# A change to a kernel

A Trainium2 kernel in raw Bass. Each change is traced through the code before it is run; then its result is given, and at the end why.

## The inputs

The reference program's inputs, by name, type and shape:

~~~text
x: float32 [8, 256, 512]
ctx_2048: float32 [8, 256, 512]
L0_xattn_Wq: float32 [512, 512]
L0_xattn_bq: float32 [512]
L0_xattn_Wkv: float32 [512, 1024]
L0_xattn_bkv: float32 [1024]
L0_xattn_Wp: float32 [512, 512]
L0_xattn_bp: float32 [512]
L0_ffn_w_gating: float32 [2, 512, 2048]
L0_ffn_w_linear: float32 [2048, 512]
~~~

## The kernel

This version passes the check below. Parts that the changes do not touch are left out, as marked.

~~~python
import concourse.bass as bass
from concourse import mybir
from contextlib import ExitStack
import math
FP32 = mybir.dt.float32
BF16 = mybir.dt.bfloat16
FP16 = mybir.dt.float16
FP8 = mybir.dt.float8e4
U8 = mybir.dt.uint8
U16 = mybir.dt.uint16
ALU = mybir.AluOpType
ACT = mybir.ActivationFunctionType
AX_X = mybir.AxisListType.X
P = 128
T = 2048
D = 512
H = 16
HD = D // H
NT = T // P
DC = D // P
F = 2048
BANK = 512
PARTS = 3
GROUP = 4
NG = H // GROUP
RING = 6
UNITS = T // BANK
PBUF = 4
HB = H // 2
ROUND = 12582912.0
LN255 = math.log(255.0)
SCALE = float(1.0 / math.sqrt(HD))
EPS = 1e-5
E4M3_SHIFT = float(2 ** 20)
E4M3_LEAST = 24576.0
def wait(eng, sem, value):
    if isinstance(value, int) and value <= 0:
        return
    eng.wait_ge(sem, value)
def carry(eng, passed):
    eng.sem_inc(passed, 1)
def projections(nc, x2, c2, A_Wq, A_bq, A_Wkv, A_bkv, keep):
    k3T, vint, vsum, vscale, qint, stats, ident, identb = keep
    ctx = ExitStack()
    with ctx:
        sb = lambda name, shape, dt: ctx.enter_context(nc.sbuf_tensor(name, shape, dt))
        pb = lambda name: ctx.enter_context(nc.psum_tensor(name, [P, BANK], FP32))
        sem = lambda name: ctx.enter_context(nc.semaphore(name))
# ... lines 49 to 79 left out
        ps_kT = [ctx.enter_context(nc.psum_tensor(f"ps_kT{i}", [P, HB, P], BF16)) for i in range(2)]
        k_cols = k3T[:, :, :].rearrange("p h (c r e) -> p h c r e", r=P, e=2)
        s_wkv, s_wq, s_bias = sem("wkv_in"), sem("wq_in"), sem("biases_in")
        s_ctx = [sem(f"ctx_in{i}") for i in range(2)]
        s_x = [sem(f"x_in{i}") for i in range(2)]
# ... lines 85 to 101 left out
        s_stat, s_qkept, s_passed = sem("q_stats"), sem("q_scale_kept"), sem("passed")
        with nc.Block() as block:
# ... lines 104 to 123 left out
            def _(pool):
                nc.gpsimd.memset(ident[:, :], 0.0).then_inc(s_ident0, 1)
                pool.wait_ge(s_ident0, 1)
                nc.gpsimd.affine_select(out=ident[:, :], in_=ident[:, :], compare_op=ALU.not_equal, fill=1.0,
                                        base=0, pattern=[[-1, P]], channel_multiplier=1).then_inc(s_ident, 1)
                pool.wait_ge(s_ident, 1)
                nc.gpsimd.tensor_copy(identb[:, :], ident[:, :]).then_inc(s_identb, 1)
                nc.gpsimd.memset(ones[:, :], 1.0).then_inc(s_ones, 1)
            @block.scalar
            def _(act):
                act.dma_start(Wkv[:, :, :], A_Wkv.rearrange("(c p) n -> p c n", p=P)).then_inc(s_wkv, 16)
                act.dma_start(bk[:, :], A_bkv[0:D].partition_broadcast(P)).then_inc(s_bias, 16)
                act.dma_start(bv[:, :], A_bkv[D:2 * D].partition_broadcast(P)).then_inc(s_bias, 16)
                act.dma_start(bq[:, :], A_bq.partition_broadcast(P)).then_inc(s_bias, 16)
                def k_columns(i, n, p):
                    c = i if p == 0 else i - 1
                    for b in range(2):
                        act.wait_ge(s_kT_ps, n * 2 + b + 1)
                        out = k_cols[0:PARTS * HD, b * HB:(b + 1) * HB, bass.ds(c, 1), :, p]
                        nc.scalar.copy(out.rearrange("p h c r -> p h (c r)"), ps_kT[b][0:PARTS * HD, :, :]).then_inc(s_k3T, 1)
# ... lines 144 to 170 left out
                def k_transposes(n, p):
                    pe.wait_ge(s_klo, n + 1)
                    for b in range(2):
                        wait(pe, s_k3T, n * 2 - 1 + b)
                        for h in range(HB):
                            last = nc.tensor.transpose(ps_kT[b][0:PARTS * HD, h, :],
                                                       krep[:, p, b * HB + h, :, :].rearrange("t a d -> t (a d)"), identb[:, :])
                        last.then_inc(s_kT_ps, 1)
                def q_product(n, p):
                    pe.wait_ge(s_xT, n + 1)
                    wait(pe, s_qf, n)
                    for c in range(DC):
                        last = nc.tensor.matmul(ps_q[:, :], xT[:, p, c, :], Wq[:, c, :],
                                                start=(c == 0), stop=(c == DC - 1))
                    last.then_inc(s_q_ps, 1)
# ... lines 186 to 230 left out
            def _(dve):
                dve.wait_ge(s_bias, 48)
                nc.vector.tensor_scalar(bq[:, :], bq[:, :], SCALE, None, ALU.mult).then_inc(s_bq, 1)
                dve.wait_ge(s_bq, 1)
                def q_quantise(n, p):
                    qflat = qf[:, :, :].rearrange("p h d -> p (h d)")
                    dve.wait_ge(s_q_ps, n + 1)
                    nc.vector.scalar_tensor_tensor(out=qflat, in0=ps_q[:, :], scalar=SCALE, in1=bq[:, :],
                                                   op0=ALU.mult, op1=ALU.add).then_inc(s_qf, 1)
                    dve.wait_ge(s_qf, n + 1)
                    nc.vector.tensor_reduce(qmax[:, :], qf[:, :, :], axis=AX_X, op=ALU.max,
                                            apply_absolute_value=True).then_inc(s_qmax, 1)
                    dve.wait_ge(s_qmax, n + 1)
                    nc.vector.tensor_scalar(qscale[:, :], qmax[:, :], 1.0 / 127.0, 1e-8, ALU.mult, ALU.max).then_inc(s_qscale, 1)
                    dve.wait_ge(s_qscale, n + 1)
                    nc.vector.reciprocal(qrecip[:, :], qscale[:, :]).then_inc(s_qrecip, 1)
# ... lines 247 to 251 left out
                    nc.vector.tensor_scalar(qint[:, bass.ds(n * D, D)], qflat, ROUND, -ROUND,
                                            ALU.add, ALU.add).then_inc(s_qint, 1)
                    dve.wait_ge(s_qint, n + 1)
                    dve.wait_ge(s_qkept, n + 1)
                def body(i, n, p):
# ... lines 257 to 261 left out
                    dve.wait_ge(s_mv, n + 1)
                    nc.vector.tensor_scalar(mv[:, 1:2], mv[:, 1:2], EPS, None, ALU.add).then_inc(s_var, 1)
                    dve.wait_ge(s_std, n + 1)
                    nc.vector.reciprocal(rstd[:, :], std[:, :]).then_inc(s_rstd, 1)
# ... lines 266 to 273 left out
                    wait(dve, s_klo, n)
                    nc.vector.tensor_tensor(kflat, ps_k[:, :], bk[:, :], ALU.add).then_inc(s_kf, 1)
                    dve.wait_ge(s_kf, n + 1)
                    nc.vector.tensor_reduce(kmax[:, :], kf[:, :, :], axis=AX_X, op=ALU.max,
                                            apply_absolute_value=True).then_inc(s_kmax, 1)
                    dve.wait_ge(s_kmax, n + 1)
                    nc.vector.tensor_scalar(kscale[:, :], kmax[:, :], 1.0 / 127.0, 1e-8, ALU.mult, ALU.max).then_inc(s_kscale, 1)
                    dve.wait_ge(s_kscale, n + 1)
                    nc.vector.reciprocal(krecip[:, :], kscale[:, :]).then_inc(s_krecip, 1)
# ... lines 283 to 285 left out
                    dve.wait_ge(s_kdiv, n + 1)
                    nc.vector.tensor_scalar(kflat, kflat, ROUND, -ROUND, ALU.add, ALU.add).then_inc(s_kround, 1)
                    dve.wait_ge(s_kround, n + 1)
                    nc.vector.tensor_tensor(kf[:, :, :], kf[:, :, :], kscale[:, :].unsqueeze(2).broadcast_to([P, H, HD]),
                                            ALU.mult).then_inc(s_kval, 1)
                    dve.wait_ge(s_v_ps, n + 1)
                    nc.vector.tensor_tensor(Vf[:, bass.ds(n, 1), :].rearrange("p a d -> p (a d)"), ps_v[:, :],
                                            bv[:, :], ALU.add).then_inc(s_vf, 1)
                    dve.wait_ge(s_khi, n + 1)
                    nc.vector.tensor_tensor(kf[:, :, :], kf[:, :, :], krep[:, p, :, 0, :], ALU.subtract).then_inc(s_krest, 1)
# ... lines 296 to 312 left out
                nc.vector.tensor_reduce(vm4[:, :], ps_ctxT[:, :].rearrange("p (c t) -> p c t", c=DC),
                                        axis=AX_X, op=ALU.max).then_inc(s_vm4, 1)
                dve.wait_ge(s_vm4, 1)
                nc.vector.tensor_scalar(vscale[:, :], vm4[:, :], 1.0 / 127.0, 1e-8, ALU.mult, ALU.max).then_inc(s_vs, 1)
                dve.wait_ge(s_vs, 1)
                nc.vector.reciprocal(vr4[:, :], vscale[:, :]).then_inc(s_vr, 1)
# ... lines 319 to 321 left out
                dve.wait_ge(s_vrow, 1)
                nc.vector.tensor_tensor(Vf[:, :, :], Vf[:, :, :], ps_xT[:, :].unsqueeze(1).broadcast_to([P, NT, D]),
                                        ALU.mult).then_inc(s_vdiv, 1)
                dve.wait_ge(s_vdiv, 1)
                nc.vector.tensor_scalar(vint[:, :, :], Vf[:, :, :], ROUND, -ROUND, ALU.add, ALU.add).then_inc(s_vint, 1)
                dve.wait_ge(s_vint, 1)
                v4 = vint[:, :, :].rearrange("p (b a) d -> p b a d", a=4)
                nc.vector.tensor_tensor(vsum[:, :, :], v4[:, :, 0, :], v4[:, :, 1, :], ALU.add).then_inc(s_vpair, 1)
                dve.wait_ge(s_vpair, 1)
                nc.vector.tensor_tensor(vsum[:, :, :], vsum[:, :, :], v4[:, :, 2, :], ALU.add).then_inc(s_vpair, 1)
                dve.wait_ge(s_vpair, 2)
                nc.vector.tensor_tensor(vsum[:, :, :], vsum[:, :, :], v4[:, :, 3, :], ALU.add).then_inc(s_vsum, 1)
                dve.wait_ge(s_vsum, 1)
def attention(nc, x2, A_Wp, A_bp, A_wg, A_wl, x1_d, wg_d, wl_d, keep, x1_mv):
    k3T, vint, vsum, vscale, qint, stats, ident, identb = keep
    WG = 2 * D * F // P // NT
    WL = F * D // P // NT
    WC = WG + WL
# ... lines 340 to 344 left out
    with ctx:
        sb = lambda name, shape, dt: ctx.enter_context(nc.sbuf_tensor(name, shape, dt))
        sem = lambda name: ctx.enter_context(nc.semaphore(name))
        prob = sb("prob", [P, PBUF, T], U8)
        probT = sb("probT", [P, 2, NT, GROUP, P], FP16)
        qrep = sb("qrep", [P, H, PARTS, HD], BF16)
        q3T = sb("q3T", [P, H, P], BF16)
        Wp = sb("Wp", [P, DC, D], FP32)
        bp = sb("bp", [P, D], FP32)
        xres = sb("xres", [P, D], FP32)
        x1 = sb("x1", [P, D], FP32)
        attn = sb("attn", [P, DC, P], FP32)
        attnT = sb("attnT", [P, DC, P], FP32)
        rsum = sb("rsum", [P, H, HD], FP32)
        minus = sb("minus", [P, P], FP16)
        qs_act = sb("qs_act", [P, H], FP32)
        qs_dve = sb("qs_dve", [P, 2, H], FP32)
        max2 = sb("max2", [P, 2, 2], FP32)
        junk2 = sb("junk2", [P, 2, 2], FP32)
        bias = sb("bias", [P, 4], FP32)
        halves = sb("halves", [P, H, 2], FP32)
        total = sb("total", [P, H], FP32)
        rtotal = sb("rtotal", [P, H], FP32)
        bn = sb("bn2", [P, 6], FP32)
        mv = sb("mv2", [P, 2], FP32)
        w_neg = sb("w_neg", [P, WC], FP32)
        w_in = sb("w_in", [P, WC], FP32)
        w_sig = sb("w_sig", [P, WC], FP32)
        w_out = sb("w_out", [P, WC], BF16)
        ps = ctx.enter_context(nc.psum_tensor("scores", [P, RING * BANK], FP32))
        pm = ctx.enter_context(nc.psum_tensor("misc", [P, BANK], FP32))
        pt = ctx.enter_context(nc.psum_tensor("transposed", [P, NT // 2, P], BF16))
        pq = pm[:, :].bitcast(BF16).rearrange("p (h t) -> p h t", h=HB)
        pairs = prob[:, :, :].rearrange("p b k -> p (b k)").bitcast(BF16).rearrange("p (b c r) -> p b c r", b=PBUF, r=P)
        words = probT[:, :, :, :, :].rearrange("p g k j q -> p (g k j q)").bitcast(U16).rearrange(
            "p (g c e j q) -> p g c e j q", g=2, e=2, j=GROUP, q=P)
        s_scores = sem("scores_ready")
        s_max, s_bias = sem("half_max"), sem("bias_ready")
        s_exp = sem("exp_written")
        s_pT, s_probT = sem("prob_transposed_in_psum"), sem("prob_words_ready")
        s_qrep, s_qT, s_q3T = sem("q_repeated"), sem("q_transposed_in_psum"), sem("q_transposed")
        s_qsa, s_qsd = sem("q_scales_act"), sem("q_scales_dve")
        s_pv, s_attn = sem("pv_in_psum"), sem("attn_copied")
        s_total, s_rtotal, s_rsum = sem("softmax_sums"), sem("softmax_recips"), sem("recips_spread")
        s_R, s_attnT = sem("recip_rows_in_psum"), sem("attn_normalised")
        s_proj, s_x1 = sem("projection_in_psum"), sem("x1_ready")
        s_xres, s_xb, s_x1out = sem("x_in_again"), sem("x_biased"), sem("x1_stored")
        s_bn, s_mv, s_kept = sem("bn2_done"), sem("mean_var2"), sem("moments_kept")
        s_wabs = sem("w_abs")
        s_win, s_wsig, s_wsum, s_wr, s_wout = (sem("w_loaded"), sem("w_sigma"), sem("w_summed"),
                                               sem("w_rounded"), sem("w_stored"))
        s_Wp, s_bp, s_const, s_passed = sem("Wp_in"), sem("bp_in"), sem("constants"), sem("passed_b")
        def tile_loop(eng, body):
            body(0, True)
            with eng.Fori(1, NT) as t:
                body(t, False)
        def bank_free(unit):
            if unit >= RING:
                return 0, (unit - RING) // 2 + 1
            before = max(v for v in range(H * UNITS) if v % RING == unit % RING)
            return 1, before // 2 + 1
        with nc.Block() as block:
            @block.sync
            def _(sp):
                sp.dma_start(Wp[:, :, :], A_Wp.rearrange("(c p) n -> p c n", p=P)).then_inc(s_Wp, 16)
                sp.dma_start(bp[:, :], A_bp.partition_broadcast(P)).then_inc(s_bp, 16)
                def body(t, first):
                    if not first:
                        sp.wait_ge(s_x1, t)
                        carry(sp, s_passed)
                    sp.dma_start(xres[:, :], x2[bass.ds(t * P, P), :]).then_inc(s_xres, 16)
                tile_loop(sp, body)
            @block.gpsimd
            def _(pool):
                nc.gpsimd.memset(minus[:, :], -1024.0).then_inc(s_const, 1)
                def q_repeat(t):
                    src = qint[:, bass.ds(t * D, D)].rearrange("p (h d) -> p h d", h=H)
                    nc.gpsimd.tensor_copy(qrep[:, :, :, :], src.unsqueeze(2).broadcast_to([P, H, PARTS, HD])).then_inc(s_qrep, 1)
                q_repeat(0)
                pool.wait_ge(s_bp, 16)
                def spread(t):
                    pool.wait_ge(s_rtotal, t * NG + NG)
                    carry(pool, s_passed)
                    nc.gpsimd.tensor_copy(rsum[:, :, :], rtotal[:, :].unsqueeze(2).broadcast_to([P, H, HD])).then_inc(s_rsum, 1)
                    pool.wait_ge(s_xres, 16 * (t + 1))
                    nc.gpsimd.tensor_tensor(xres[:, :], xres[:, :], bp[:, :], ALU.add).then_inc(s_xb, 1)
                def store(t):
                    pool.wait_ge(s_x1, t + 1)
                    pool.dma_start(x1_d[bass.ds(t * P, P), :], x1[:, :]).then_inc(s_x1out, 16)
                    pool.wait_ge(s_x1out, (t + 1) * 16)
                def body(t, first):
                    wait(pool, s_wsum, t)
                    pool.dma_start(w_in[:, 0:WG], wg_flat[bass.ds(t, 1), :, :].rearrange("a p c -> p (a c)")).then_inc(s_win, 16)
                    pool.dma_start(w_in[:, WG:WC], wl_flat[bass.ds(t, 1), :, :].rearrange("a p c -> p (a c)")).then_inc(s_win, 16)
                    pool.wait_ge(s_qT, t * 2 + 2)
                    carry(pool, s_passed)
                    q_repeat(t + 1)
                    if not first:
                        spread(t - 1)
                    pool.wait_ge(s_win, t * 32 + 32)
                    carry(pool, s_passed)
                    nc.gpsimd.tensor_scalar(w_sig[:, :], w_in[:, :], E4M3_SHIFT, 0.0, ALU.mult, ALU.max).then_inc(s_wabs, 1)
                    nc.gpsimd.tensor_scalar(w_neg[:, :], w_in[:, :], -E4M3_SHIFT, 0.0, ALU.mult, ALU.max).then_inc(s_wabs, 1)
                    pool.wait_ge(s_wabs, t * 3 + 2)
                    nc.gpsimd.tensor_tensor(w_sig[:, :], w_sig[:, :], w_neg[:, :], ALU.add).then_inc(s_wabs, 1)
                    pool.wait_ge(s_wabs, t * 3 + 3)
                    carry(pool, s_passed)
                    nc.gpsimd.tensor_scalar(w_sig[:, :], w_sig[:, :], E4M3_LEAST, None, ALU.max).then_inc(s_wsig, 1)
                    pool.wait_ge(s_wsig, t + 1)
                    nc.gpsimd.tensor_tensor(w_in[:, :], w_in[:, :], w_sig[:, :], ALU.add).then_inc(s_wsum, 1)
                    pool.wait_ge(s_wsum, t + 1)
                    wait(pool, s_wout, t * 32)
# ... lines 457 to 459 left out
                    pool.dma_start(wld_flat[bass.ds(t, 1), :, :].rearrange("a p c -> p (a c)"), w_out[:, WG:WC]).then_inc(s_wout, 16)
                    if not first:
                        store(t - 1)
                tile_loop(pool, body)
                spread(NT - 1)
                store(NT - 1)
                pool.wait_ge(s_x1out, 16 * NT)
                pool.wait_ge(s_wout, 32 * NT)
            @block.tensor
            def _(pe):
                def pv_part(t, g, c):
                    if c == 0:
                        pe.wait_ge(s_probT, t * H + (g + 1) * GROUP)
                    nc.tensor.matmul(pm[:, 0:P], vsum[:, c, g * P:(g + 1) * P], minus[:, :], start=(c == 0), stop=False,
                                     skip_group_check=True)
                    for kb in range(4 * c, 4 * c + 4):
                        for j in range(GROUP):
                            last = nc.tensor.matmul(pm[j * HD:(j + 1) * HD, 0:P],
                                                    vint[:, kb, g * P + j * HD:g * P + (j + 1) * HD],
                                                    probT[:, g % 2, kb, j, :], start=False,
                                                    stop=(kb == NT - 1), skip_group_check=True)
                    if c == 3:
                        last.then_inc(s_pv, 1)
                def recip_rows(t):
                    pe.wait_ge(s_rsum, t + 1)
                    pe.wait_ge(s_attn, t * NG + NG)
                    for g in range(NG):
                        last = nc.tensor.matmul(pm[:, g * P:(g + 1) * P],
                                                rsum[:, g * GROUP:(g + 1) * GROUP, :].rearrange("p h d -> p (h d)"),
                                                ident[:, :], start=True, stop=True)
                    last.then_inc(s_R, 1)
                def project(t, c):
                    if c == 0:
                        pe.wait_ge(s_attnT, t + 1)
                    last = nc.tensor.matmul(pm[:, :], attnT[:, c, :], Wp[:, c, :], start=(c == 0), stop=(c == DC - 1),
                                            skip_group_check=True)
                    if c == DC - 1:
                        last.then_inc(s_proj, 1)
                def q_transposes(t, b):
                    pe.wait_ge(s_qrep, t + 1)
                    for h in range(HB):
                        last = nc.tensor.transpose(pq[0:PARTS * HD, h, :],
                                                   qrep[:, b * HB + h, :, :].rearrange("t a d -> t (a d)"), identb[:, :])
                    last.then_inc(s_qT, 1)
                def prob_transposes(t, h):
                    pe.wait_ge(s_exp, t * (2 * H) + 2 * (h + 1))
                    wait(pe, s_probT, t * H + h)
                    for c in range(NT // 2):
                        last = nc.tensor.transpose(pt[:, c, :], pairs[:, h % PBUF, c, :], identb[:, :])
                    last.then_inc(s_pT, 1)
                def jobs(h, t, first):
                    if h == 0:
                        if not first:
                            pe.wait_ge(s_attn, t * NG - 1)
                        q_transposes(t, 1)
                    if not first:
                        if h in (2, 3):
                            if h == 2:
                                pe.wait_ge(s_q3T, t * 2 + 2)
                            pv_part(t - 1, 3, 2 * h - 4)
                            pv_part(t - 1, 3, 2 * h - 3)
                        if h == 5:
                            recip_rows(t - 1)
                        if h in (8, 9):
                            if h == 8:
                                pe.wait_ge(s_attn, t * NG + 1)
                            project(t - 1, 2 * h - 16)
                            project(t - 1, 2 * h - 15)
                    for g, at in ((0, 6), (1, 10), (2, 14)):
                        if h in (at, at + 1):
                            if h == at and g == 0:
                                if first:
                                    pe.wait_ge(s_q3T, 2)
                                else:
                                    pe.wait_ge(s_attnT, t)
                            if h == at and g == 1:
                                if first:
                                    pe.wait_ge(s_attn, 1)
                                else:
                                    pe.wait_ge(s_x1, t)
                            if h == at and g == 2:
                                pe.wait_ge(s_q3T, t * 2 + 3)
                            pv_part(t, g, 2 * (h - at))
                            pv_part(t, g, 2 * (h - at) + 1)
                    if h == 12:
                        pe.wait_ge(s_attn, t * NG + 2)
                        q_transposes(t + 1, 0)
                def body(t, first):
                    for h in range(H):
                        if h % HB == 0:
                            pe.wait_ge(s_q3T, t * 2 + h // HB + 1)
                        for u in range(UNITS):
                            unit = h * UNITS + u
                            back, halves_done = bank_free(unit)
                            if not (first and back):
                                pe.wait_ge(s_exp, (t - back) * (2 * H) + halves_done)
                            b = unit % RING
                            nc.tensor.matmul(ps[:, b * BANK:(b + 1) * BANK], q3T[0:PARTS * HD, h, :],
                                             k3T[0:PARTS * HD, h, u * BANK:(u + 1) * BANK],
                                             start=True, stop=True).then_inc(s_scores, 1)
                            if u == 1:
                                if h >= 2:
                                    prob_transposes(t, h - 2)
                                elif not first:
                                    prob_transposes(t - 1, H + h - 2)
                        jobs(h, t, first)
                pe.wait_ge(s_const, 1)
                pe.wait_ge(s_Wp, 16)
                q_transposes(0, 0)
                tile_loop(pe, body)
                last = NT - 1
                prob_transposes(last, H - 2)
                prob_transposes(last, H - 1)
                pe.wait_ge(s_attn, last * NG + 3)
                for c in range(4):
                    pv_part(last, 3, c)
                recip_rows(last)
# ... lines 577 to 579 left out
            def _(dve):
                def totals(t, g):
                    hs = slice(g * GROUP, (g + 1) * GROUP)
                    dve.wait_ge(s_exp, t * (2 * H) + 2 * GROUP * (g + 1))
                    if g == 0:
                        wait(dve, s_rsum, t)
                    nc.vector.tensor_tensor(total[:, hs], halves[:, hs, 0], halves[:, hs, 1], ALU.add).then_inc(s_total, 1)
                    dve.wait_ge(s_total, t * NG + g + 1)
                    nc.vector.reciprocal(rtotal[:, hs], total[:, hs]).then_inc(s_rtotal, 1)
                def split_words(t, h):
                    g, j = h // GROUP, h % GROUP
                    dve.wait_ge(s_pT, t * H + h + 1)
                    wait(dve, s_pv, t * NG + g - 1)
                    src = pt[:, :, :].rearrange("p c q -> p (c q)").bitcast(U16).rearrange("p (c q) -> p c q", q=P)
                    nc.vector.tensor_scalar(words[:, g % 2, :, 0, j, :], src, 0xFF, 0x6400,
                                            ALU.bitwise_and, ALU.bitwise_or)
                    nc.vector.tensor_scalar(words[:, g % 2, :, 1, j, :], src, 8, 0x6400,
                                            ALU.logical_shift_right, ALU.bitwise_or).then_inc(s_probT, 1)
                def normalise(t):
                    dve.wait_ge(s_R, t + 1)
                    nc.vector.tensor_tensor(attnT[:, :, :], attn[:, :, :], pm[:, :].rearrange("p (c t) -> p c t", c=DC),
                                            ALU.mult).then_inc(s_attnT, 1)
                def residual(t):
                    dve.wait_ge(s_proj, t + 1)
                    dve.wait_ge(s_xb, t + 1)
                    nc.vector.tensor_tensor(x1[:, :], pm[:, :], xres[:, :], ALU.add).then_inc(s_x1, 1)
                    dve.wait_ge(s_x1, t + 1)
                    nc.vector.bn_stats(bn[:, :], x1[:, :]).then_inc(s_bn, 1)
                def moments(t):
                    dve.wait_ge(s_bn, t + 1)
                    carry(dve, s_passed)
                    nc.vector.bn_aggr(mv[:, :], bn[:, :]).then_inc(s_mv, 1)
                    dve.wait_ge(s_mv, t + 1)
                    nc.vector.tensor_copy(x1_mv[:, bass.ds(t, 1), :].rearrange("p a m -> p (a m)"), mv[:, :]).then_inc(s_kept, 1)
                def body(t, first):
                    wait(dve, s_bias, t * H)
                    nc.vector.tensor_copy(qs_dve[:, :, :], stats[:, bass.ds(t, 1), 1:3, :].rearrange("p a s h -> p (a s) h")).then_inc(s_qsd, 1)
                    for h in range(H):
                        for half in range(2):
                            unit = h * UNITS + 2 * half
                            b = unit % RING
                            dve.wait_ge(s_scores, t * (H * UNITS) + unit + 2)
                            nc.vector.tensor_reduce(max2[:, h % 2, half:half + 1], ps[:, b * BANK:(b + 2) * BANK],
                                                    axis=AX_X, op=ALU.max).then_inc(s_max, 1)
                            if half == 0:
                                if h >= 2:
                                    split_words(t, h - 2)
                                elif not first:
                                    split_words(t - 1, H + h - 2)
                        if h == 0:
                            dve.wait_ge(s_qsd, t + 1)
                        dve.wait_ge(s_max, t * (2 * H) + 2 * (h + 1))
                        back = t * (2 * H) + 2 * (h - 3)
                        wait(dve, s_exp, back)
                        carry(dve, s_passed)
                        nc.vector.tensor_tensor_reduce(out=junk2[:, h % 2, :], in0=max2[:, h % 2, :],
                                                       in1=qs_dve[:, 1, h:h + 1].broadcast_to([P, 2]),
                                                       scale=qs_dve[:, 0, h:h + 1], scalar=3.0e38, op0=ALU.add, op1=ALU.min,
                                                       accum_out=bias[:, h % 4:h % 4 + 1]).then_inc(s_bias, 1)
                        if not first:
                            if h == 2:
                                totals(t - 1, 3)
                            if h == 5:
                                normalise(t - 1)
                            if h == 9:
                                residual(t - 1)
                            if h == 10:
                                moments(t - 1)
                        if h in (6, 10, 14):
                            totals(t, (h - 6) // 4)
                tile_loop(dve, body)
                last = NT - 1
                split_words(last, H - 2)
                split_words(last, H - 1)
                totals(last, 3)
                normalise(last)
                residual(last)
                moments(last)
                dve.wait_ge(s_kept, NT)
            @block.scalar
            def _(act):
                def q_columns(t, b):
                    act.wait_ge(s_qT, t * 2 + b + 1)
                    nc.scalar.copy(q3T[0:PARTS * HD, b * HB:(b + 1) * HB, :], pq[0:PARTS * HD, :, :]).then_inc(s_q3T, 1)
                def scaled(t, g):
                    act.wait_ge(s_pv, t * NG + g + 1)
                    if g == 0:
                        wait(act, s_attnT, t)
                    nc.scalar.activation(attn[:, g, :], pm[:, 0:P], ACT.Copy, scale=vscale[:, g:g + 1]).then_inc(s_attn, 1)
                def body(t, first):
                    wait(act, s_exp, t * (2 * H))
                    nc.scalar.copy(qs_act[:, :], stats[:, bass.ds(t, 1), 0, :].rearrange("p a h -> p (a h)")).then_inc(s_qsa, 1)
                    act.wait_ge(s_qsa, t + 1)
                    for h in range(H):
                        act.wait_ge(s_bias, t * H + h + 1)
                        wait(act, s_pT, t * H + h - PBUF + 1)
                        if h % GROUP == 0:
                            wait(act, s_total, (t - 1) * NG + h // GROUP + 1)
                        for half in range(2):
                            b = (h * UNITS + 2 * half) % RING
                            nc.scalar.activation(prob[:, h % PBUF, half * 2 * BANK:(half + 1) * 2 * BANK],
                                                 ps[:, b * BANK:(b + 2) * BANK], ACT.Exp,
                                                 bias=bias[:, h % 4:h % 4 + 1], scale=qs_act[:, h:h + 1],
                                                 accum_out=halves[:, h, half:half + 1]).then_inc(s_exp, 1)
                        if not first and h == 3:
                            scaled(t - 1, 3)
                        if h in (7, 11, 15):
                            scaled(t, (h - 7) // 4)
                        if h == 0:
                            q_columns(t, 1)
                        if h == 12:
                            q_columns(t + 1, 0)
                q_columns(0, 0)
                tile_loop(act, body)
                scaled(NT - 1, 3)
def ffn(nc, x1_d, wg_d, wl_d, out2, x1_mv, identb):
    TC = BANK
    NC = T // TC
    TT = TC // P
    HT = F // P
    PIECES = HT // 2
    LAG = 3
    ctx = ExitStack()
    with ctx:
        sb = lambda name, shape, dt: ctx.enter_context(nc.sbuf_tensor(name, shape, dt))
        pb = lambda name: ctx.enter_context(nc.psum_tensor(name, [P, BANK], FP32))
        sem = lambda name: ctx.enter_context(nc.semaphore(name))
# ... lines 707 to 726 left out
        y_ps = [ps_o[i][:, 0:D // 2].bitcast(BF16).rearrange("p (c t) -> p c t", c=DC) for i in range(TT)]
        s_w = [sem(f"weights_in{i}") for i in range(PIECES)]
        s_yT_ps, s_yT = sem("y_transposed_in_psum"), sem("y_transposed")
        s_x1 = [sem(f"x1_in{i}") for i in range(NC)]
# ... lines 731 to 737 left out
        with nc.Block() as block:
            def store(sp, c):
                sp.wait_ge(s_of, TT * (c + 1))
                sp.dma_start(out2[c * TC:(c + 1) * TC, :].rearrange("(a p) d -> p a d", p=P), of[:, :, :]).then_inc(s_store, 16)
            @block.sync
            def _(sp):
                for c in range(NC):
                    sp.dma_start(x1[:, c * TT:(c + 1) * TT, :],
                                 x1_d[c * TC:(c + 1) * TC, :].rearrange("(a p) d -> p a d", p=P)).then_inc(s_x1[c], 16)
                for c in range(NC - 1):
                    store(sp, c)
                store(sp, NC - 1)
                sp.wait_ge(s_store, 16 * NC)
            @block.scalar
            def _(act):
# ... lines 753 to 761 left out
                for t in range(NT):
                    act.wait_ge(s_yT_ps, t + 1)
                    nc.scalar.copy(yT[:, :, t * P:(t + 1) * P], y_ps[t % 4]).then_inc(s_yT, 1)
                def body(c, first):
                    for h in range(HT):
                        n = c * HT + h
# ... lines 768 to 782 left out
            def _(dve):
                nc.vector.tensor_scalar(x1_mv[:, :, 1], x1_mv[:, :, 1], EPS, None, ALU.add).then_inc(s_var, 1)
                dve.wait_ge(s_std, 1)
                nc.vector.reciprocal(rstd[:, :], std[:, :]).then_inc(s_rstd, 1)
                dve.wait_ge(s_rstd, 1)
                for t in range(NT):
# ... lines 789 to 795 left out
                    nc.vector.tensor_copy(y16[:, t % 2, :], y8[:, t % 2, :]).then_inc(s_y16, 1)
                def body(c, first, par=None):
                    for h in range(HT):
                        n = c * HT + h
# ... lines 800 to 807 left out
                        nc.vector.tensor_scalar(sig[:, b, :], act_b[:, b, :], -E4M3_SHIFT, E4M3_LEAST,
                                                ALU.mult, ALU.max).then_inc(s_sig, 1)
                        dve.wait_ge(s_sig, 2 * n + 1)
                        nc.vector.scalar_tensor_tensor(out=sig[:, b, :], in0=act_b[:, b, :], scalar=E4M3_SHIFT,
                                                       in1=sig[:, b, :], op0=ALU.mult, op1=ALU.max).then_inc(s_sig, 1)
                        dve.wait_ge(s_sig, 2 * n + 2)
                        nc.vector.tensor_tensor(summed[:, b, :], act_b[:, b, :], sig[:, b, :], ALU.add).then_inc(s_sum, 1)
                    for a in range(TT):
                        dve.wait_ge(s_ob, c * TT + a + 1)
                        if a == 0:
                            wait(dve, s_store, c * 16)
                        nc.vector.tensor_tensor(of[:, a, :], ob[:, a, :], x1[:, c * TT + a, :], ALU.add).then_inc(s_of, 1)
                for c in range(NC):
                    body(c, c == 0, c % 2)
            @block.gpsimd
            def _(pool):
                def body(c, first):
                    for h in range(HT):
                        n = c * HT + h
                        pool.wait_ge(s_sum, n + 1)
                        wait(pool, s_lin, n - 3)
                        nc.gpsimd.tensor_tensor(hid[:, h % 4, :], summed[:, h % 2, :], sig[:, h % 2, :], ALU.subtract).then_inc(s_hid, 1)
                body(0, True)
                for c in range(1, NC):
                    body(c, False)
            @block.tensor
            def _(pe):
                def linear(c, h):
# ... lines 836 to 845 left out
                    else:
                        pe.wait_ge(s_o, (c + 1) * TT)
                        pe.sem_inc(s_lin, 1)
                def body(c, first):
                    for h in range(HT):
                        n = c * HT + h
# ... lines 852 to 878 left out
def build(nc, A_x, A_ctx, A_Wq, A_bq, A_Wkv, A_bkv, A_Wp, A_bp, A_wg, A_wl, out):
# ... lines 880 to 882 left out
    x1_d = nc.dram_tensor("x1_scratch", (T, D), FP32, kind="Internal").ap()
    wg_d = nc.dram_tensor("wg_scratch", (2, D, F), BF16, kind="Internal").ap()
    wl_d = nc.dram_tensor("wl_scratch", (F, D), BF16, kind="Internal").ap()
    with nc.sbuf_tensor("x1_mv", [P, NT, 2], FP32) as x1_mv, nc.sbuf_tensor("identb", [P, P], BF16) as identb:
      ctx = ExitStack()
      with ctx:
        sb = lambda name, shape, dt: ctx.enter_context(nc.sbuf_tensor(name, shape, dt))
# ... lines 890 to 899 left out
        s_pad = ctx.enter_context(nc.semaphore("pad_cleared"))
        with nc.Block() as block:
            @block.vector
            def _(dve):
                nc.vector.memset(keep[4][:, NT * D:], 0.0).then_inc(s_pad, 1)
                dve.wait_ge(s_pad, 1)
# ... lines 906 to 908 left out
_INS = ['x', 'ctx_2048', 'L0_xattn_Wq', 'L0_xattn_bq', 'L0_xattn_Wkv', 'L0_xattn_bkv', 'L0_xattn_Wp', 'L0_xattn_bp',
        'L0_ffn_w_gating', 'L0_ffn_w_linear']
def kernel(**inputs):
# ... lines 912 to 917 left out
    for name in _INS:
        a = _np.ascontiguousarray(inputs[name])
        arrays[f"in_{name}_dram"] = a
        args.append(nc.dram_tensor(f"in_{name}_dram", a.shape, _mybir.dt.from_np(a.dtype), kind="ExternalInput").ap())
    args.append(nc.dram_tensor("out_0_dram", (8, 256, 512), _mybir.dt.float32, kind="ExternalOutput").ap())
# ... lines 923 to 926 left out
~~~

## The check

Each version is built for the chip and then run in the instruction-level simulator with its race detector on. The run must end, and the outputs must be finite and agree with the reference within bounds. A version can fail by a data race, a semaphore race, a deadlock, NaN or inf, wrong values, a read of memory that it has not written, or a refusal by the build. The simulator fills memory that was never written with NaN and refuses most reads of bytes that still belong to an earlier tile.

## Change 1, to the kernel above

~~~diff
--- before.py
+++ after.py
@@ -25,8 +25,10 @@
 NG = H // GROUP
 RING = 6
 UNITS = T // BANK
+PIECES = ((0, 2), (2, 1), (3, 1))
 PBUF = 4
 HB = H // 2
+SHARED = tuple(h for h in range(H) if h % 4 != 3)
 ROUND = 12582912.0
 LN255 = math.log(255.0)
 SCALE = float(1.0 / math.sqrt(HD))
@@ -359,8 +361,8 @@
         minus = sb("minus", [P, P], FP16)
         qs_act = sb("qs_act", [P, H], FP32)
         qs_dve = sb("qs_dve", [P, 2, H], FP32)
-        max2 = sb("max2", [P, 2, 2], FP32)
-        junk2 = sb("junk2", [P, 2, 2], FP32)
+        max3 = sb("max3", [P, 2, len(PIECES)], FP32)
+        junk3 = sb("junk3", [P, 2, len(PIECES)], FP32)
         bias = sb("bias", [P, 4], FP32)
         halves = sb("halves", [P, H, 2], FP32)
         total = sb("total", [P, H], FP32)
@@ -376,12 +378,15 @@
         pt = ctx.enter_context(nc.psum_tensor("transposed", [P, NT // 2, P], BF16))
         pq = pm[:, :].bitcast(BF16).rearrange("p (h t) -> p h t", h=HB)
         pairs = prob[:, :, :].rearrange("p b k -> p (b k)").bitcast(BF16).rearrange("p (b c r) -> p b c r", b=PBUF, r=P)
+        upper_bytes = pt[:, :, :].rearrange("p c q -> p (c q)").bitcast(U8).rearrange("p (c q e) -> p c q e", q=P, e=2)[:, :, :, 1]
+        words16 = probT[:, :, :, :, :].rearrange("p g (c e) j q -> p g c e j q", e=2)
         words = probT[:, :, :, :, :].rearrange("p g k j q -> p (g k j q)").bitcast(U16).rearrange(
             "p (g c e j q) -> p g c e j q", g=2, e=2, j=GROUP, q=P)
         s_scores = sem("scores_ready")
         s_max, s_bias = sem("half_max"), sem("bias_ready")
         s_exp = sem("exp_written")
         s_pT, s_probT = sem("prob_transposed_in_psum"), sem("prob_words_ready")
+        s_upper = sem("upper_words_ready")
         s_qrep, s_qT, s_q3T = sem("q_repeated"), sem("q_transposed_in_psum"), sem("q_transposed")
         s_qsa, s_qsd = sem("q_scales_act"), sem("q_scales_dve")
         s_pv, s_attn = sem("pv_in_psum"), sem("attn_copied")
@@ -470,6 +475,7 @@
                 def pv_part(t, g, c):
                     if c == 0:
                         pe.wait_ge(s_probT, t * H + (g + 1) * GROUP)
+                        pe.wait_ge(s_upper, t * len(SHARED) + sum(h < (g + 1) * GROUP for h in SHARED))
                     nc.tensor.matmul(pm[:, 0:P], vsum[:, c, g * P:(g + 1) * P], minus[:, :], start=(c == 0), stop=False,
                                      skip_group_check=True)
                     for kb in range(4 * c, 4 * c + 4):
@@ -504,6 +510,10 @@
                 def prob_transposes(t, h):
                     pe.wait_ge(s_exp, t * (2 * H) + 2 * (h + 1))
                     wait(pe, s_probT, t * H + h)
+                    if h > 0 and h - 1 in SHARED:
+                        pe.wait_ge(s_upper, t * len(SHARED) + SHARED.index(h - 1) + 1)
+                    elif h == 0:
+                        wait(pe, s_upper, t * len(SHARED))
                     for c in range(NT // 2):
                         last = nc.tensor.transpose(pt[:, c, :], pairs[:, h % PBUF, c, :], identb[:, :])
                     last.then_inc(s_pT, 1)
@@ -557,11 +567,10 @@
                             nc.tensor.matmul(ps[:, b * BANK:(b + 1) * BANK], q3T[0:PARTS * HD, h, :],
                                              k3T[0:PARTS * HD, h, u * BANK:(u + 1) * BANK],
                                              start=True, stop=True).then_inc(s_scores, 1)
-                            if u == 1:
-                                if h >= 2:
-                                    prob_transposes(t, h - 2)
-                                elif not first:
-                                    prob_transposes(t - 1, H + h - 2)
+                        if h >= 2:
+                            prob_transposes(t, h - 2)
+                        elif not first:
+                            prob_transposes(t - 1, H + h - 2)
                         jobs(h, t, first)
                 pe.wait_ge(s_const, 1)
                 pe.wait_ge(s_Wp, 16)
@@ -591,10 +600,12 @@
                     dve.wait_ge(s_pT, t * H + h + 1)
                     wait(dve, s_pv, t * NG + g - 1)
                     src = pt[:, :, :].rearrange("p c q -> p (c q)").bitcast(U16).rearrange("p (c q) -> p c q", q=P)
-                    nc.vector.tensor_scalar(words[:, g % 2, :, 0, j, :], src, 0xFF, 0x6400,
-                                            ALU.bitwise_and, ALU.bitwise_or)
-                    nc.vector.tensor_scalar(words[:, g % 2, :, 1, j, :], src, 8, 0x6400,
-                                            ALU.logical_shift_right, ALU.bitwise_or).then_inc(s_probT, 1)
+                    last = nc.vector.tensor_scalar(words[:, g % 2, :, 0, j, :], src, 0xFF, 0x6400,
+                                                   ALU.bitwise_and, ALU.bitwise_or)
+                    if h not in SHARED:
+                        last = nc.vector.tensor_scalar(words[:, g % 2, :, 1, j, :], src, 8, 0x6400,
+                                                       ALU.logical_shift_right, ALU.bitwise_or)
+                    last.then_inc(s_probT, 1)
                 def normalise(t):
                     dve.wait_ge(s_R, t + 1)
                     nc.vector.tensor_tensor(attnT[:, :, :], attn[:, :, :], pm[:, :].rearrange("p (c t) -> p c t", c=DC),
@@ -615,40 +626,38 @@
                     wait(dve, s_bias, t * H)
                     nc.vector.tensor_copy(qs_dve[:, :, :], stats[:, bass.ds(t, 1), 1:3, :].rearrange("p a s h -> p (a s) h")).then_inc(s_qsd, 1)
                     for h in range(H):
-                        for half in range(2):
-                            unit = h * UNITS + 2 * half
-                            b = unit % RING
-                            dve.wait_ge(s_scores, t * (H * UNITS) + unit + 2)
-                            nc.vector.tensor_reduce(max2[:, h % 2, half:half + 1], ps[:, b * BANK:(b + 2) * BANK],
-                                                    axis=AX_X, op=ALU.max).then_inc(s_max, 1)
-                            if half == 0:
-                                if h >= 2:
-                                    split_words(t, h - 2)
-                                elif not first:
-                                    split_words(t - 1, H + h - 2)
-                        if h == 0:
-                            dve.wait_ge(s_qsd, t + 1)
-                        dve.wait_ge(s_max, t * (2 * H) + 2 * (h + 1))
-                        back = t * (2 * H) + 2 * (h - 3)
-                        wait(dve, s_exp, back)
-                        carry(dve, s_passed)
-                        nc.vector.tensor_tensor_reduce(out=junk2[:, h % 2, :], in0=max2[:, h % 2, :],
-                                                       in1=qs_dve[:, 1, h:h + 1].broadcast_to([P, 2]),
-                                                       scale=qs_dve[:, 0, h:h + 1], scalar=3.0e38, op0=ALU.add, op1=ALU.min,
-                                                       accum_out=bias[:, h % 4:h % 4 + 1]).then_inc(s_bias, 1)
+                        if h >= 3:
+                            split_words(t, h - 3)
+                        elif not first:
+                            split_words(t - 1, H + h - 3)
                         if not first:
                             if h == 2:
                                 totals(t - 1, 3)
-                            if h == 5:
+                            if h == 6:
                                 normalise(t - 1)
-                            if h == 9:
+                            if h == 10:
                                 residual(t - 1)
-                            if h == 10:
+                            if h == 11:
                                 moments(t - 1)
                         if h in (6, 10, 14):
                             totals(t, (h - 6) // 4)
+                        for i, (u, n) in enumerate(PIECES):
+                            b = (h * UNITS + u) % RING
+                            dve.wait_ge(s_scores, t * (H * UNITS) + h * UNITS + u + n)
+                            nc.vector.tensor_reduce(max3[:, h % 2, i:i + 1], ps[:, b * BANK:(b + n) * BANK],
+                                                    axis=AX_X, op=ALU.max).then_inc(s_max, 1)
+                        if h == 0:
+                            dve.wait_ge(s_qsd, t + 1)
+                        dve.wait_ge(s_max, (t * H + h + 1) * len(PIECES))
+                        wait(dve, s_exp, t * (2 * H) + 2 * (h - 3))
+                        carry(dve, s_passed)
+                        nc.vector.tensor_tensor_reduce(out=junk3[:, h % 2, :], in0=max3[:, h % 2, :],
+                                                       in1=qs_dve[:, 1, h:h + 1].broadcast_to([P, len(PIECES)]),
+                                                       scale=qs_dve[:, 0, h:h + 1], scalar=3.0e38, op0=ALU.add, op1=ALU.min,
+                                                       accum_out=bias[:, h % 4:h % 4 + 1]).then_inc(s_bias, 1)
                 tile_loop(dve, body)
                 last = NT - 1
+                split_words(last, H - 3)
                 split_words(last, H - 2)
                 split_words(last, H - 1)
                 totals(last, 3)
@@ -661,6 +670,13 @@
                 def q_columns(t, b):
                     act.wait_ge(s_qT, t * 2 + b + 1)
                     nc.scalar.copy(q3T[0:PARTS * HD, b * HB:(b + 1) * HB, :], pq[0:PARTS * HD, :, :]).then_inc(s_q3T, 1)
+                def upper_words(t, h):
+                    if h not in SHARED:
+                        return
+                    g, j = h // GROUP, h % GROUP
+                    act.wait_ge(s_pT, t * H + h + 1)
+                    wait(act, s_pv, t * NG + g - 1)
+                    nc.scalar.activation(words16[:, g % 2, :, 1, j, :], upper_bytes, ACT.Copy, bias=1024.0).then_inc(s_upper, 1)
                 def scaled(t, g):
                     act.wait_ge(s_pv, t * NG + g + 1)
                     if g == 0:
@@ -681,16 +697,22 @@
                                                  ps[:, b * BANK:(b + 2) * BANK], ACT.Exp,
                                                  bias=bias[:, h % 4:h % 4 + 1], scale=qs_act[:, h:h + 1],
                                                  accum_out=halves[:, h, half:half + 1]).then_inc(s_exp, 1)
-                        if not first and h == 3:
-                            scaled(t - 1, 3)
-                        if h in (7, 11, 15):
-                            scaled(t, (h - 7) // 4)
-                        if h == 0:
-                            q_columns(t, 1)
-                        if h == 12:
-                            q_columns(t + 1, 0)
+                            if half == 0:
+                                if not first and h == 3:
+                                    scaled(t - 1, 3)
+                                if h in (7, 11, 15):
+                                    scaled(t, (h - 7) // 4)
+                                if h == 0:
+                                    q_columns(t, 1)
+                                if h == 12:
+                                    q_columns(t + 1, 0)
+                        if h >= 1:
+                            upper_words(t, h - 1)
+                        elif not first:
+                            upper_words(t - 1, H - 1)
                 q_columns(0, 0)
                 tile_loop(act, body)
+                upper_words(NT - 1, H - 1)
                 scaled(NT - 1, 3)
 def ffn(nc, x1_d, wg_d, wl_d, out2, x1_mv, identb):
     TC = BANK
~~~

### Trace

1. The hunks in order.
   - Global `PIECES = ((0, 2), (2, 1), (3, 1))` and `SHARED` (h % 4 != 3, 12 heads).
   - `max2`/`junk2` become `max3`/`junk3`, with 3 columns.
   - New views `upper_bytes` (of `pt`) and `words16` (of `probT`), and new semaphore `s_upper`.
   - PE: `pv_part` and `prob_transposes` wait on `s_upper`; the transposes move behind all four score units.
   - DVE: `split_words` skips the upper words of shared heads and lags by three heads; totals, normalise, residual and moments move; the maxima come in three pieces; one more tail split.
   - ACT: new `upper_words(h-1)` after both exps; `scaled` and `q_columns` move between the halves.

2. Names. `ffn` assigns its own local `PIECES = HT // 2`, so the global tuple does not reach it. `attention` assigns none, so it reads the tuple. No printed line still uses `max2` or `junk2`. The SBUF growth is 16 bytes per partition.

3. Do the pieces cover the heads and stay in the ring? Head 0 uses banks 0-1, 2, 3. Head 1 has units 4..7, giving banks 4-5, 0, 1. Head 2 gives 2-3, 4, 5. The pair starts at an even bank, at most 4, so it never wraps. The score waits are +2, +3, +4, matching the units read. `s_max` gains 3 per head and the wait is `(t * H + h + 1) * len(PIECES)`: 3 at (0,0), 768 at (15,15). All three columns are written before the reduce reads them.

4. Is the new ACT operand legal and the value right? `pt` holds 8*128 bf16 words, 2 KiB, one bank. `upper_bytes` is [P, 8, 128] with a step of 2 bytes and offset 1. The Trainium skill's PSUM page lets ScalarE read any dtype at a multiple of its element size, so a byte at an odd address is legal. The output is fp16 in SBUF. Copy with bias 1024.0 gives 1024 + byte, 1024..1279, exact in fp16 and equal to 0x6400 | byte. `words16` splits kb into (c e), as `words` does, so index e = 1 names the same places. Heads 3, 7, 11, 15 still get both words from DVE. Every word has one writer.

5. Does PE read complete words? For g = 0 `pv_part` waits `s_probT` 16t+4 and `s_upper` 12t+3; for g = 3 it waits 16t+16 and 12t+12. ACT increments in head order. The overwriting of `probT` is held by `wait(act, s_pv, t * NG + g - 1)`: group 2 waits 4t+1, which is pv of group 0, the last user of buffer 0. Group 0 waits 4t-1, pv of (t-1, 2). That closes both directions.

6. Is `pt` overwritten too early? Transposes of head h wait for `s_probT` 16t+h and, when h-1 is shared, its `s_upper` number. At h = 4, head 3 has no ACT read, and head 2's was already awaited at h = 3. At h = 0 the wait is 12t, all of the previous tile. Nothing is left open.

7. Does ACT's wait in `upper_words(h-1)` make a cycle? It needs transposes(h-1), issued after scores(h+1). Units 2 and 3 of h+1 need exp half 0 of h, already issued by ACT. Transposes(h-1) need split(h-2), which DVE does at the start of its trip h+1 after bias h, and upper(h-2), from ACT's trip h-1. At the tile edge, ACT trip 15 waits for transposes(14), issued after scores(t+1, 0). Unit 2 there has the last earlier user 62, so it needs 32 halves, both issued. `s_q3T` 2t+3 came from ACT trip 12. No cycle here.

8. Jobs lying between. jobs(0) waits for `scaled(t-1,2)` from ACT 15. jobs(2) needs split(t-1, 15), at DVE trip 2, and upper 12t, complete. jobs(5) needs `scaled(t-1,3)` from ACT 3 and totals from DVE 2. jobs(6) needs normalise, which is before the DVE maxima of head 6 and itself needs only jobs(5). jobs(8) needs ACT 7. jobs(10) needs residual at DVE 10, which needs jobs(9) and Pool's bias add. jobs(12) needs ACT 11; jobs(14) needs ACT 12 and split(11), at DVE 14. All are reachable.

9. `scaled` and `q_columns` now precede exp half 1. At ACT 3 half 0 is done and `s_pv` comes from jobs(3), behind scores 3 and transposes(1), which need split(0) and upper(0). At ACT 12 `q_columns` needs jobs(12), behind transposes(10) with split(9) and upper(9). At ACT 0 it needs jobs(0), behind transposes(t-1, 14) with split(13), done at DVE trip 0, and upper(13), done at ACT 14. None of them needs a second half of its own head.

10. The tail. DVE splits 13, 14, 15; PE transposes 14 after split(13), then 15. ACT's last trip gets transposes(14) from PE's tail; `upper_words(NT - 1, H - 1)` returns at once. The counts end at `s_probT` 256 and `s_upper` 192, as PE expects.

11. Other reuse. `prob` slots: ACT waits `s_pT` 16t+h-3, so head h-4 is transposed. Bias slots keep `s_exp` 2(h-3). `max3[:, h % 2]` is rewritten two heads later on the same in-order DVE queue, behind a wait for the intervening head's maxima. `halves` keeps its `s_total` wait. `pm` keeps the waits before each writer.

12. Do DVE and ACT meet in one bank? Both read `pt` after the same `s_pT`; nothing orders split(h) against upper(h). The Trainium skill's PSUM page says two engines on one bank and quadrant at once raise a collision on the chip, reads against reads included. This is a real hardware hazard. Neither access writes, however, so there is no value conflict for a race detector that tracks writes against accesses. Whether the simulator counts two concurrent reads as a bank conflict is not settled by the printed lines, so this stays open.

13. SBUF writes by the two engines interleave in `probT`: e = 0 from DVE, e = 1 from ACT, in separate 256-byte runs. The bytes are disjoint, so a detector that follows access patterns has nothing to report.

14. Weighing. Counts, liveness, values and reuse all close. The riskiest new access is ACT's read of `pt`; against PE's overwrite it is closed by `pe.wait_ge(s_upper, t * len(SHARED) + SHARED.index(h - 1) + 1)`. The remaining risk is the unordered ACT and DVE reads of that one bank, which would show as B if the check counts reads against reads. The forecast is a pass, with that reservation.

Verdict before the run: it passes the check (chance of passing: 66 in 100).

### Result

The version failed with a data race.

~~~text
PsumBankConflict: PSUM bank conflict (core 0): DVE READ(transposed) and the earlier Activation READ(transposed) both use PSUM bank 7, partitions 0-31, and nothing orders them: the earlier instruction is Activation instruction #124 and engine DVE is only synchronized with Activation instructions through #122.
Prior Instruction I-3067 : ACT Activation wait:S[prob_transposed_in_psum]>=1 out=[dt.float16@probT_set+512:[[16384, 128], [1024, 8], [1, 128]]] in=[dt.uint8@transposed_set+1:[[2048, 128], [2, 1024]], 1024, 1, 0] func=ActivationFunctionType.Copy  update:S[upper_words_ready]++1
Current Instruction I-2358 : DVE TensorScalarPtr wait:S[prob_transposed_in_psum]>=1 out=[dt.uint16@probT_set:[[16384, 128], [1024, 8], [1, 128]]] in=[dt.uint16@transposed_set:[[1024, 128], [1, 1024]], 255, 25600] op0=AluOpType.bitwise_and reverse0=False op1=AluOpType.bitwise_or reverse1=False apply_transpose=False is_tensor_scalar_addr=False is_scalar_tensor_tensor=False is_tensor_tensor_scan=False negate_second_output=False  update:S[prob_words_ready]++1
~~~

## Trying a fix

Step 12 found this and left it open: ACT #124, I-3067, is the byte read in `upper_words`; DVE I-2358 is the mask in `split_words`. Both wait only for `prob_transposed_in_psum` 1 on bank 7. Shared heads need one order; ACT first suits DVE's three-head lag.

~~~diff
--- before.py
+++ after.py
@@ -599,4 +599,6 @@
                     g, j = h // GROUP, h % GROUP
                     dve.wait_ge(s_pT, t * H + h + 1)
+                    if h in SHARED:
+                        dve.wait_ge(s_upper, t * len(SHARED) + SHARED.index(h) + 1)
                     wait(dve, s_pv, t * NG + g - 1)
                     src = pt[:, :, :].rearrange("p c q -> p (c q)").bitcast(U16).rearrange("p (c q) -> p c q", q=P)
~~~

DVE now reads `pt` after ACT's read of the same shared head, and the PE waits already order different heads. The new risk is a cycle: split(h) in DVE trip h+3 needs the end of ACT trip h+1, which needs bias h+1 and transposes(h) in PE trip h+2, all issued without split(h). The counts run 12 per tile, also in the tail. An ordering fault hidden behind this first stop remains possible, but none is visible in the printed lines. Chance of passing: 85 in 100.

The patched version passed the check.

The pass confirms that the added DVE wait removes the conflict and brings no deadlock; the patched version was not run on a chip. The patch cures the fault and keeps the split of the words between the engines. It gives up only DVE's and ACT's chance to read `pt` together for one shared head. The PE waits on `s_upper` are now implied by `s_probT`. No other printed place needs the same mend.

## Why change 1 failed

The deciding rule stands in the Trainium skill's PSUM page: two engines may not use one bank and quadrant at once, reads against reads included. Before the change only DVE read `pt`, so `s_pT` ordered it after PE's write and `s_probT` ordered PE's next write after it. On a chip, that page measured overlapping ScalarE and VectorE reads as raising `PSUM_COLLISION`, with mostly wrong data.

The trace in hindsight. Step 12 found the exact pair and the rule that covers reads against reads, then discounted it: "Neither access writes, however, so there is no value conflict for a race detector". The check names a data race without limiting it to value conflicts, and the skill page's bank and quadrant rule does not depend on a write. Step 14 rightly kept the unordered reads as the remaining risk, but it closed ACT's read of `pt` only against PE's overwrite and still forecast a pass.

The counts in steps 3, 5 and 6 agree with the code, and step 13 is right that the SBUF bytes are disjoint. The first run stopped at the conflict and so did not test liveness, steps 7 to 10. The patched version ran to its end with all the waits of the change and one more.

To carry over. When a change gives a second engine a read of a PSUM tile, look for an order between the two readers, by a direct wait or through another engine, since a shared wait on the producer alone leaves them unordered. Unordered ScalarE and VectorE reads of one bank and quadrant conflict even though neither writes.
